# A change to a kernel

A Trainium2 kernel in raw Bass. Each change is traced through the code before it is run; then its result is given, and at the end why.

## The inputs

From the reference program:

~~~python
kernel_name = 'mk_hybrid_d2_jaxref_r8_5ebb2f'
~~~

The reference program's inputs, by name, type and shape:

~~~text
L0_attn_a_x: float32 [4, 512, 128]
L0_attn_a_w_qkv: float32 [128, 384]
L0_attn_a_b_qkv: float32 [384]
L0_attn_a_w_out: float32 [128, 128]
L0_attn_a_b_out: float32 [128]
L0_attn_a_w1_rpe: float32 [1, 32]
L0_attn_a_b1_rpe: float32 [32]
L0_attn_a_w2_rpe: float32 [32, 16]
L0_attn_a_b2_rpe: float32 [16]
L0_attn_b_Wq: float32 [128, 128]
L0_attn_b_Wk: float32 [128, 128]
L0_attn_b_Wv: float32 [128, 128]
L0_attn_b_Wo: float32 [128, 128]
L0_attn_b_bo: float32 [128]
L0_attn_b_gamma: float32 [128]
L0_attn_b_beta: float32 [128]
L0_ffn_gate_w: float32 [8, 128]
L0_ffn_w1: float32 [8, 128, 512]
L0_ffn_w2: float32 [8, 512, 128]
L1_attn_a_w_in: float32 [128, 512]
L1_attn_a_conv_w: float32 [256, 1, 4]
L1_attn_a_conv_b: float32 [256]
L1_attn_a_w_xproj: float32 [256, 32]
L1_attn_a_w_dt: float32 [256, 256]
L1_attn_a_b_dt: float32 [256]
L1_attn_a_A_log: float32 [256, 16]
L1_attn_a_D: float32 [256]
L1_attn_a_w_out: float32 [256, 128]
L1_attn_a_ln_g: float32 [128]
L1_attn_a_ln_b: float32 [128]
L1_attn_b_Wq: float32 [128, 128]
L1_attn_b_Wk: float32 [128, 128]
L1_attn_b_Wv: float32 [128, 128]
L1_attn_b_Wb: float32 [128, 4]
L1_attn_b_conv_q: float32 [128, 1, 4]
L1_attn_b_conv_k: float32 [128, 1, 4]
L1_attn_b_conv_v: float32 [128, 1, 4]
L1_attn_b_g: float32 [32]
L1_attn_b_Wo: float32 [128, 128]
L1_ffn_gate_weight: float32 [32, 128]
L1_ffn_gate_bias: float32 [32]
L1_ffn_w_gate: float32 [32, 128, 64]
L1_ffn_w_up: float32 [32, 128, 64]
L1_ffn_w_down: float32 [32, 64, 128]
L1_ffn_shared_w_gate: float32 [128, 64]
L1_ffn_shared_w_up: float32 [128, 64]
L1_ffn_shared_w_down: float32 [64, 128]
L1_ffn_anchor_w_gate: float32 [16, 128, 32]
L1_ffn_anchor_w_up: float32 [16, 128, 32]
L1_ffn_anchor_w_down: float32 [16, 32, 128]
~~~

## The kernel

This version passes the check below. Parts that the changes do not touch are left out, as marked.

~~~python
from contextlib import ExitStack
import concourse.bass as bass
from concourse import mybir
F32 = mybir.dt.float32
F32R = mybir.dt.float32r
BF16 = mybir.dt.bfloat16
I32 = mybir.dt.int32
ALU = mybir.AluOpType
ACT = mybir.ActivationFunctionType
AX_X = mybir.AxisListType.X
P = 128
B, T, D = 4, 512, 128
NT = B * T // P
TPB = T // P
# ... lines 15 to 23 left out
        self.ident = self.sb("ident", [P, P])
        self.ident16 = self.sb("ident16", [P, P], BF16)
        self.eps = self.sb("eps", [P, 1])
        self.bank = [ctx.enter_context(nc.psum_tensor(f"bank{i}", [P, 512], F32)) for i in range(8)]
    def sb(self, name, shape, dt=F32, ctx=None):
        return (ctx or self.ctx).enter_context(self.nc.sbuf_tensor(name, shape, dt))
    def sem(self, name):
        s = self.nc.alloc_semaphore(name=name)
        self.own.append(s)
        return s
# ... lines 34 to 38 left out
    def __init__(self, eng, sem, waited=None):
        self.eng, self.sem, self.n, self.base, self.waited = eng, sem, 0, 0, waited
# ... lines 41 to 51 left out
def bcast(ap, *dims):
    return bass.AP(ap.tensor, ap.offset, [ap.ap[0], *dims])
class Norm:
# ... lines 55 to 81 left out
    def normalise(self, dve, link):
# ... lines 83 to 85 left out
        for j in range(NT):
            dve.tensor_scalar(k.xn[:, j, :], k.x[:, j, :], self.mv[:, j, 0:1], self.rstd[:, j:j + 1],
                              ALU.subtract, ALU.mult).then_inc(self.xn_ready, 1)
    def tensor(self, pe, src=None, ready=None):
        k = self.k
        src = k.xn if src is None else src
# ... lines 92 to 97 left out
    def scalar_copy(self, act):
        k = self.k
        for g in range(B):
            act.wait_ge(self.turned, g + 1)
            act.activation(k.xnT[:, g * T:(g + 1) * T], k.bank[g][:], ACT.Copy).then_inc(self.xnT_ready, 1)
def layer_attention(k, tag, w_qkv, b_qkv, w_out, b_out, w1_rpe, b1_rpe, w2_rpe, b2_rpe):
    nc = k.nc
    HID, H = w2_rpe.shape
    HD = D // H
    PARTS = 8
    LIVE = 6 * HD
# ... lines 109 to 114 stand in the diff
    VW = 32
    STEPS = 8
    LAG = 11
    LAST = GROUPS * STEPS
    RING1, RING2, NPT, NSLOT = 3, 3, 8, 3
    PRODUCTS = [(0, 0), (0, 1), (1, 0), (1, 1), (0, 2), (2, 0)]
    with ExitStack() as ctx:
        def sb(name, shape, dt=F32):
            return k.sb(f"{tag}_{name}", shape, dt, ctx)
        def sem(name):
            return k.sem(f"{tag}_{name}")
# ... lines 126 to 130 left out
        w1c = sb("w1c", [HID, 1])
        b1c = sb("b1c", [HID, 1])
# ... lines 133 to 149 stand in the diff
        part = sb("part", [P, 2, 3, NT, D], BF16)
        stack = sb("stack", [P, NSLOT, 2, TPB, GH, PARTS, HD], BF16)
        qkT = sb("qkT", [P, NSLOT, 2, 2, T], BF16)
        qmT = sb("qmT", [P, 2, 2, T], BF16)
# ... lines 154 to 158 left out
        mag = probT[0:HID, 2:4, :].rearrange("p a t -> p (a t)")
        curve = rel[0:H]
# ... lines 161 to 166 stand in the diff
        loaded_bias, loaded_parts = [sem("loaded_bias0"), sem("loaded_bias1")], [sem("loaded_parts0"), sem("loaded_parts1")]
        order, pool_order, act_order = sem("order"), sem("pool_order"), sem("act_order")
        rel_ready, curve_turned, curve_ready, curve_split, curve_stored = (
            sem("rel_ready"), sem("curve_turned"), sem("curve_ready"), sem("curve_split"), sem("curve_stored"))
        turn_ready, ident_ready, reversed_done, xnR_ready = sem("turn_ready"), sem("ident_ready"), sem("reversed"), sem("xnR_ready")
# ... lines 172 to 174 left out
        scored, biased, scored_back, exped = sem("scored"), sem("biased"), sem("scored_back"), sem("exped")
        mixed, mixT_ready, mix_back, o_ready = sem("mixed"), sem("mixT_ready"), sem("mix_back"), sem("o_ready")
        o_turned, oT_ready, projected, added, x_ready = sem("o_turned"), sem("oT_ready"), sem("projected"), sem("added"), sem("x_ready")
        FIRST, END = -STEPS, (GROUPS - 1) * STEPS + 2 * LAG + 1
# ... lines 179 to 192 left out
        def _(sp):
# ... lines 194 to 199 left out
            sp.dma_start(wout[:], w_out).then_inc(loaded_w, 16)
# ... lines 201 to 221 stand in the diff
            link = Link(pool, pool_order)
            pool.iota(rel, [[1, SPAN]], base=1 - T, channel_multiplier=0, allow_small_or_imprecise_dtypes=True).then_inc(rel_ready, 1)
# ... lines 224 to 227 left out
            for slot in range(NSLOT):
# ... lines 229 to 234 left out
            pool.tensor_tensor(k.x[:], k.x[:], bcast(bout[:, 0:1], (0, NT), (1, D)), ALU.add).then_inc(x_ready, 1)
            def split(b):
                tiles = slice(b * TPB, (b + 1) * TPB)
                pool.wait_ge(qkv_ready, (b + 1) * TPB)
                for s in range(2):
                    whole, left = rest[:, 0, :, :], rest[:, 1, :, :]
# ... lines 241 to 248 left out
            for n in range(GROUPS + 1):
                if 0 < n < B:
                    split(n)
                if n < GROUPS:
                    g, b = n // B, n % B
                    tiles, columns = slice(b * TPB, (b + 1) * TPB), slice(g * GH * HD, (g + 1) * GH * HD)
                    if n >= NSLOT:
                        pool.wait_ge(turned, turn_place[n - NSLOT, 1, True] + 1)
                    for s in range(2):
                        for r, pair in enumerate(PRODUCTS):
                            last = pool.tensor_copy(stack[:, n % NSLOT, s, :, :, r, :], part[:, s, pair[s], tiles, columns].rearrange("p j (h d) -> p j h d", d=HD))
                    last.then_inc(stacked, 1)
                if n:
                    g, b = (n - 1) // B, (n - 1) % B
                    tiles, columns = slice(b * TPB, (b + 1) * TPB), slice(g * GH * HD, (g + 1) * GH * HD)
# ... lines 264 to 267 left out
        @block.scalar
# ... lines 269 to 275 stand in the diff
            act.wait_ge(loaded_r, 64)
            link(act.activation(mag, mag, ACT.Relu, bias=b1c[:, 0:1], scale=w1c[:, 0:1]))
            norm.scalar_copy(act)
            for i in range(2):
# ... lines 280 to 286 stand in the diff
                bank = k.bank[7][:].bitcast(BF16)
                if maxima:
                    act.activation(qmT[:, n % 2, hp, :], bank[:, 0:T], ACT.Copy).then_inc(copied, 1)
                else:
                    act.activation(qkT[:, n % NSLOT, hp, :, :].rearrange("p s t -> p (s t)"), bank, ACT.Copy).then_inc(copied, 1)
            def exp(u):
                act.wait_ge(scored_back, u + 1)
                if u >= NPT:
                    act.wait_ge(mixed, (u - NPT) // GH + 1)
                act.activation(probT[:, u % NPT, :], k.bank[3 + u % RING2][:], ACT.Exp).then_inc(exped, 1)
            for step in range(FIRST, END):
# ... lines 298 to 303 left out
                if n is not None:
# ... lines 305 to 307 left out
                    act.activation(mixT[:, n % 2, :], k.bank[6][:], ACT.Copy).then_inc(mixT_ready, 1)
            for g in range(B):
                act.wait_ge(o_turned, g + 1)
                act.activation(oT[:, g * T:(g + 1) * T], k.bank[g][:], ACT.Copy).then_inc(oT_ready, 1)
        @block.vector
        def _(dve):
# ... lines 314 to 320 left out
            dve.tensor_tensor(mag, mag, side, ALU.mult).then_inc(side_ready, 1)
# ... lines 322 to 325 left out
            def split_first_batch():
                dve.wait_ge(qkv_ready, TPB)
                for s in range(2):
                    left = rest[:, s, :, :]
                    for i in range(3):
                        src = qk[:, 0:TPB, s, :] if i == 0 else left
                        last = dve.tensor_copy(part[:, s, i, 0:TPB, :], src)
                        if i < 2:
                            link(last)
                            link(dve.tensor_tensor(left, src, part[:, s, i, 0:TPB, :], ALU.subtract))
# ... lines 336 to 338 left out
            for t in range(NT):
# ... lines 340 to 344 left out
                dve.scalar_tensor_tensor(qk[:, t, 0, :], ps[:, 0:D], SCALE, bqkv[:, 0:D], ALU.mult, ALU.add)
# ... lines 346 to 352 stand in the diff
                n, r, e = u // (2 * STEPS), u // 2 % STEPS, u % 2
                hp, j = r // TPB, r % TPB
# ... lines 355 to 357 left out
                first = bcast(bias[:, n // B % 2, 2 * hp + e, T - P + j * P:T - P + j * P + 1], (-P, TPB), (1, P))
                dve.tensor_tensor_reduce(out=neg[:, u % 2, :].rearrange("p (c i) -> p c i", i=P), in0=k.bank[u % RING1][:].rearrange("p (c i) -> p c i", i=P),
                                         in1=first, scale=-1.0, scalar=3e38, op0=ALU.add, op1=ALU.min,
                                         accum_out=nmax[:, n % 2, hp, j, e:e + 1]).then_inc(biased, 1)
            def lay_maxima(n, hp):
                dve.wait_ge(biased, (2 * n + hp + 1) * STEPS)
                if n or hp:
                    dve.wait_ge(m_ready, 2 * n + hp)
                src, slots = nmax[:, n % 2, hp, :, :], stack[:, n % NSLOT, 0, :, 2 * hp:2 * hp + 2, :, 0]
# ... lines 367 to 369 left out
            for step in range(END):
                n, r = step // STEPS, step % STEPS
                if step < LAST:
                    if r == 0 and n % B == 0:
                        dve.wait_ge(loaded_bias[n // B % 2], 16 * (n // B // 2 + 1))
# ... lines 375 to 381 left out
                if n is not None:
# ... lines 383 to 389 left out
                    dve.tensor_tensor(dst, ov[:, :, :, 0:HD], rsum[:].unsqueeze(3).to_broadcast([P, TPB, GH, HD]), ALU.mult).then_inc(o_ready, 1)
# ... lines 391 to 396 left out
        def _(pe):
            pe.wait_ge(act_order, 1)
            for i in range(2):
                pe.matmul(k.bank[4 + i][0:H, :], w2[:], mag[:, i * T:(i + 1) * T], start=True, stop=True).then_inc(curve_turned, 1)
# ... lines 401 to 408 left out
            for t in range(NT):
# ... lines 410 to 412 left out
                    pe.wait_ge(qkv_ready, t - 3)
# ... lines 414 to 420 stand in the diff
                if maxima:
                    pe.wait_ge(m_ready, 2 * n + hp + 1)
# ... lines 423 to 426 left out
                backs = sum(group_at(at, 2 * LAG) is not None for at in range(step))
# ... lines 428 to 435 left out
            def score(step):
                n, r = step // STEPS, step % STEPS
                hp, j = r // TPB, r % TPB
                if j == 0:
                    pe.wait_ge(copied, turn_place[n, hp, False] + 1)
                for e in range(2):
                    u, rows = 2 * step + e, slice(64 * e, 64 * e + LIVE)
                    if u >= RING1:
                        pe.wait_ge(biased, u - RING1 + 1)
                    pe.matmul(k.bank[u % RING1][:], qkT[rows, n % NSLOT, hp, 0, j * P:(j + 1) * P], qkT[rows, n % NSLOT, hp, 1, :],
                              start=True, stop=True).then_inc(scored, 1)
            def score_back(at):
                n, r = at // STEPS, at % STEPS
                c, hp = r // 2, r % 2
# ... lines 450 to 466 stand in the diff
                    pe.wait_ge(v1_ready, n + 1)
                    if n:
                        pe.wait_ge(mixT_ready, n)
                for h in range(GH):
                    last = pe.matmul(k.bank[6][VW * h:VW * (h + 1), :], v1[:, n % 2, c, h, :], probT[:, (n * 2 * STEPS + GH * c + h) % NPT, :],
                                     start=(c == 0), stop=(c == TPB - 1), tile_position=(0, VW * h))
# ... lines 473 to 503 left out
def layer_moe_experts(k, tag, gate_w, w1, w2):
    nc = k.nc
    E, F = w1.shape[0], w1.shape[2]
# ... lines 507 to 509 left out
    R = B * E
    assert CAP == P and CAP % 8 == 0 and E % 2 == 0 and FT == B
    with ExitStack() as ctx:
        def sb(name, shape, dt=F32):
            return k.sb(f"{tag}_{name}", shape, dt, ctx)
        def sem(name):
            return k.sem(f"{tag}_{name}")
# ... lines 517 to 526 left out
        rows = sb("rows", [R, 2, T])
# ... lines 528 to 545 left out
        loaded_w = [sem("loaded_w0"), sem("loaded_w1")]
# ... lines 547 to 557 left out
        def _(sp):
            sp.dma_start(gw[:], gate_w).then_inc(loaded_gw, 16)
            sp.sem_inc(w_used, 2)
            with sp.Fori(0, E // 2) as i:
                for s in range(2):
                    sp.wait_ge(w_used, i * 2 + s + 1)
                    sp.dma_start(w1s[:, s, :], w1[bass.ds(i * 2 + s, 1), :, :].rearrange("e d f -> d (e f)")).then_inc(loaded_w[s], 16)
# ... lines 565 to 567 left out
        def _(pool):
# ... lines 569 to 573 left out
            for i in range(2):
                pool.wait_ge(part_made, i + 1)
                pool.tensor_tensor(left[:], k.xn[:] if i == 0 else left[:], xpart[:, i, :, :], ALU.subtract).then_inc(part_taken, 1)
            pool.wait_ge(slots_ready, 1)
            with pool.Fori(0, E // 2) as i:
                for s in range(2):
                    pool.wait_ge(pick_used, i * 2 + s + 1)
                    pool.tensor_copy(own[:, s, :], slots[:, bass.ds(i * 2 + s, 1), :].rearrange("p e j -> p (e j)")).then_inc(own_ready, 1)
# ... lines 582 to 743 left out
def layer_linear_attention(k, tag, Wq, Wk, Wv, Wo, bo, gamma, beta):
    nc = k.nc
    with ExitStack() as ctx:
        def sb(name, shape, dt=F32):
            return k.sb(f"{tag}_{name}", shape, dt, ctx)
        def sem(name):
            return k.sem(f"{tag}_{name}")
# ... lines 751 to 773 left out
        loaded_w = sem("loaded_w")
# ... lines 775 to 782 left out
        def _(sp):
            for dst, src in ((wqv[:, 0:D], Wq), (wqv[:, D:2 * D], Wv), (wk[:], Wk), (wo[:], Wo)):
                sp.dma_start(dst, src).then_inc(loaded_w, 16)
            for dst, src in ((bov, bo), (gam, gamma), (bet, beta)):
                sp.dma_start(dst[:], src.partition_broadcast(P)).then_inc(loaded_w, 16)
        @block.gpsimd
        def _(pool):
# ... lines 790 to 792 left out
            pool.tensor_tensor(xb[:], k.xn[:], bcast(bov[:, 0:1], (0, NT), (1, D)), ALU.add).then_inc(pool_order, 1)
            pool.tensor_tensor(k.x[:], k.x[:], bcast(bet[:, 0:1], (0, NT), (1, D)), ALU.add).then_inc(pool_order, 1)
        @block.scalar
        def _(act):
            norm.scalar_sqrt(act)
            norm.scalar_copy(act)
            for t in range(NT):
                act.wait_ge(qmax_ready, t + 1)
                act.wait_ge(v_ready, t + 1)
                act.activation(qe[:, t, :], k.bank[4 + t % 2][:, 0:D], ACT.Exp, bias=nqmax[:, t:t + 1], accum_out=qsum[:, t:t + 1]).then_inc(qe_ready, 1)
            for b in range(B):
                act.wait_ge(kmax_ready, b + 1)
                act.activation(keT[:, b, :], k.bank[6 + b % 2][:], ACT.Exp, bias=nkmax[:, b:b + 1], accum_out=ksum[:, b:b + 1]).then_inc(ke_ready, 1)
            for b in range(B):
                act.wait_ge(q_turned, b + 1)
                act.activation(qeT[:, b, :], k.bank[2 + b % 2][:], ACT.Copy).then_inc(qT_copied, 1)
# ... lines 809 to 896 left out
def layer_scan(k, tag, w_in, conv_w, conv_b, w_xproj, w_dt, b_dt, A_log, Dskip, w_out, ln_g, ln_b):
    nc = k.nc
    DI, N = A_log.shape
    TAPS = conv_w.shape[2]
    C = DI // P
    G2 = 4 // C
# ... lines 903 to 908 stand in the diff
        def sem(name):
            return k.sem(f"{tag}_{name}")
        norm = Norm(k, tag, ctx)
        both = sb("both", [P, 2, NT])
# ... lines 913 to 916 left out
        win = sb("win", [D, 2 * DI])
# ... lines 918 to 924 stand in the diff
        z2 = sb("z2", [P, NT, D])
        xp = sb("xp", [P, C, B, TAPS - 1 + T])
        xc = sb("xc", [P, C, B, T])
# ... lines 928 to 941 stand in the diff
        bc_done, bc_ready, dt_done, dt_ready, soft_ready = sem("bc_done"), sem("bc_ready"), sem("dt_done"), sem("dt_ready"), sem("soft_ready")
        dtx_ready, skip_ready = sem("dtx_ready"), sem("skip_ready")
        bT_done, bT_ready, dtx_turned, diag_ready, pushed = sem("bT_done"), sem("bT_ready"), sem("dtx_turned"), sem("diag_ready"), sem("pushed")
# ... lines 945 to 954 stand in the diff
            sp.dma_start(win[:], w_in).then_inc(loaded_w, 16)
            sp.dma_start(cw[:], conv_w.rearrange("(c p) a k -> p c (a k)", p=P)).then_inc(loaded_w, 16)
# ... lines 957 to 964 stand in the diff
            sp.dma_start(lngb[:, 1:2], ln_b.rearrange("(d a) -> d a", a=1)).then_inc(loaded_w, 16)
        @block.gpsimd
        def _(pool):
# ... lines 968 to 995 stand in the diff
                act.wait_ge(norm.turned, g + 1)
                act.activation(k.xnT[:, g * T:(g + 1) * T], k.bank[g][:], ACT.Identity, bias=lngb[:, 1:2], scale=lngb[:, 0:1])\
                   .then_inc(norm.xnT_ready, 1)
            def silu(b):
                for c in range(C):
                    act.wait_ge(conv_ready, b * C + c + 1)
                    act.activation(xc[:, c, b, :], xc[:, c, b, :], ACT.Silu).then_inc(xc_ready, 1)
            act.wait_ge(pool_order, 1)
            for b in range(B):
                for m in range(2 * C):
# ... lines 1006 to 1008 left out
                    if m < C:
                        act.activation(xp[:, m, b, TAPS - 1:], bank[:], ACT.Copy).then_inc(xz_copied, 1)
# ... lines 1011 to 1013 left out
                    silu(b - 1)
# ... lines 1015 to 1021 stand in the diff
                    link(act.activation(dtx[:, c, b, :], k.bank[i % 4][:], ACT.Abs, bias=cols[:, 1, c:c + 1]))
                    act.activation(dtx[:, c, b, :], dtx[:, c, b, :], ACT.Exp, scale=-1.0).then_inc(dt_ready, 1)
            act.wait_ge(dt_ready, C * B)
            for c in range(C):
                act.activation(dtx[:, c, :, :], dtx[:, c, :, :], ACT.Ln, bias=1.0).then_inc(soft_ready, 1)
# ... lines 1027 to 1046 stand in the diff
            for t in range(NT):
                last = dve.bn_stats(norm.stats[:, t, :], k.x[:, t, :])
# ... lines 1049 to 1056 left out
            for t in range(NT):
                dve.tensor_scalar(z2[:, t, :], k.x[:, t, :], norm.mv[:, t, 0:1], both_rstd[:, 1, t:t + 1],
                                  ALU.subtract, ALU.mult).then_inc(z2_ready, 1)
            dve.tensor_scalar(grow[:], both_rstd[:, 0, :], 1.0, None, ALU.add)
            dve.scalar_tensor_tensor(shift[:], norm.mv[:, :, 0], -1.0, both_rstd[:, 0, :], ALU.mult, ALU.mult).then_inc(shift_ready, 1)
            dve.wait_ge(loaded_w, 16 * (NW + 1))
            dve.wait_ge(pool_order, 1)
            for b in range(B):
                for c in range(C):
                    dve.wait_ge(xz_copied, b * 2 * C + c + 1)
                    link(dve.tensor_scalar(xc[:, c, b, :], xp[:, c, b, 0:T], cw[:, c, 0:1], cols[:, 0, c:c + 1], ALU.mult, ALU.add))
                    for j in range(1, TAPS):
                        last = dve.scalar_tensor_tensor(xc[:, c, b, :], xp[:, c, b, j:j + T], cw[:, c, j:j + 1], xc[:, c, b, :], ALU.mult, ALU.add)
                        if j < TAPS - 1:
# ... lines 1071 to 1084 stand in the diff
                link(dve.tensor_tensor(dt_[:, c, :, :], dt_[:, c, :, :], dtx[:, c, :, :], ALU.add))
                dve.tensor_tensor(dtx[:, c, :, :], dt_[:, c, :, :], xc[:, c, :, :], ALU.mult).then_inc(dtx_ready, 1)
            dve.wait_ge(bT_done, 1)
            dve.wait_ge(dtx_ready, C)
            for c in range(C):
                dve.tensor_scalar(xc[:, c, :, :], xc[:, c, :, :], cols[:, 2, c:c + 1], None, ALU.mult).then_inc(skip_ready, 1)
            for b in range(B):
                dve.wait_ge(dtx_turned, b * C + 2)
                dve.tensor_copy(dtxT[:, b * TPB:(b + 1) * TPB, 1, :], k.bank[b * C + 1][:].rearrange("p (j d) -> p j d", d=P)).then_inc(dtxT_ready[1], 1)
            def scan(q):
                i = q % UN
                dve.wait_ge(keep_ready, q + 1)
                dve.wait_ge(pushed, q + 1)
                if q >= UN:
# ... lines 1099 to 1110 stand in the diff
                    c, b = i % C, g * G2 + i // C
                    dve.tensor_tensor(zs[:, c, b, :], zs[:, c, b, :], k.bank[i][:], ALU.mult).then_inc(gated, 1)
            for q in range(UNITS):
                scan(q)
                if q % Q == GATE_AT and q > Q:
                    gate(q // Q - 1)
                if q:
                    weigh(q - 1)
            weigh(UNITS - 1)
            gate(B // G2 - 1)
# ... lines 1121 to 1126 left out
        def _(pe):
            norm.tensor(pe, z2, z2_ready)
            pe.wait_ge(loaded_w, 16 * (NW + 1))
# ... lines 1130 to 1135 left out
                    pe.matmul(k.bank[4 + i % 4][:], win[:, m * P:(m + 1) * P], k.xnT[:, b * T:(b + 1) * T], start=True, stop=True).then_inc(xz_done, 1)
            pe.wait_ge(xz_copied, 2 * C * B)
# ... lines 1138 to 1144 stand in the diff
                    if i >= 4:
                        pe.wait_ge(gated, i - 3)
# ... lines 1147 to 1157 stand in the diff
            pe.wait_ge(bT_ready, 1)
            for b in range(B):
                for c in range(C):
# ... lines 1161 to 1195 stand in the diff
                for i in range(UN):
# ... lines 1197 to 1211 stand in the diff
            pe.wait_ge(gated, C * B + C * B)
# ... lines 1213 to 1218 left out
def layer_moe_tokens(k, tag, gate_weight, gate_bias, w_gate, w_up, w_down, s_gate, s_up, s_down, a_gate, a_up, a_down):
    nc = k.nc
    E, I = w_gate.shape[0], w_gate.shape[2]
# ... lines 1222 to 1225 left out
    ET, AT = E * I // P, L * AI // P
# ... lines 1227 to 1232 left out
    RING, LAG = 3, 2
    U = B * TILES
    with ExitStack() as ctx:
        def sb(name, shape, dt=F32):
            return k.sb(f"{tag}_{name}", shape, dt, ctx)
        def sem(name):
            return k.sem(f"{tag}_{name}")
# ... lines 1240 to 1255 left out
        sc, cw, rest = (k.xnT[:, i * T:(i + 1) * T].rearrange("p (j e) -> p j e", e=E) for i in range(3))
        masked, low, work, work1 = (k.xn[:, i * TPB:(i + 1) * TPB, :].rearrange("p a (b e) -> p (a b) e", e=E) for i in range(4))
# ... lines 1258 to 1274 left out
        spread = sb("spread", [P, (ET + AT) * P], BF16)
# ... lines 1276 to 1283 left out
        loaded_gw, loaded_early, loaded_in, loaded_w = sem("loaded_gw"), sem("loaded_early"), sem("loaded_in"), sem("loaded_w")
# ... lines 1285 to 1295 left out
        NE, NI, NW = 4, 2, 3
# ... lines 1297 to 1400 left out
        def _(dve):
# ... lines 1402 to 1468 left out
            def add_acc(c):
                dve.wait_ge(acc_turned, c + 1)
                xc = k.x[:, c * TPB:(c + 1) * TPB, :].rearrange("p j d -> p (j d)")
# ... lines 1472 to 1571 left out
def layer_delta(k, tag, Wq, Wk, Wv, Wb, conv_q, conv_k, conv_v, g, Wo):
    nc = k.nc
    H = Wb.shape[1]
# ... lines 1575 to 1579 left out
    with ExitStack() as ctx:
        def sb(name, shape, dt=F32):
            return k.sb(f"{tag}_{name}", shape, dt, ctx)
        def sem(name):
            return k.sem(f"{tag}_{name}")
# ... lines 1585 to 1620 left out
        loaded_w = sem("loaded_w")
# ... lines 1622 to 1633 left out
        NW = 5 + 3 + H
# ... lines 1635 to 1818 left out
        def _(pe):
# ... lines 1820 to 1849 left out
            for n in range(2 * B):
# ... lines 1851 to 1854 left out
                for j in range(TPB):
                    src = (kb[:, b, j * P:(j + 1) * P], s3[:, 2, b, j * P:(j + 1) * P])[i]
# ... lines 1857 to 1929 left out
def build(nc, a, out):
    with ExitStack() as ctx:
        k = Core(nc, ctx)
        x_loaded, made = k.sem("x_loaded"), k.sem("made")
        with nc.Block() as block:
            @block.sync
            def _(sp):
                sp.dma_start(k.x[:], a["L0_attn_a_x"].rearrange("b (j p) d -> p (b j) d", p=P)).then_inc(x_loaded, 16)
                sp.wait_ge(x_loaded, 16)
            @block.gpsimd
            def _(pool):
                link = Link(pool, made)
                link(pool.memset(k.eps[:], LN_EPS))
                pool.memset(k.ident16[:], 0.0)
                link(pool.memset(k.ident[:], 0.0))
                for m in (k.ident, k.ident16):
                    pool.affine_select(out=m[:], in_=m[:], compare_op=ALU.not_equal, fill=1.0,
                                       base=0, pattern=[[-1, P]], channel_multiplier=1)
        l0a = [a[f"L0_attn_a_{n}"] for n in ("w_qkv", "b_qkv", "w_out", "b_out", "w1_rpe", "b1_rpe", "w2_rpe", "b2_rpe")]
        l0f = [a[f"L0_ffn_{n}"] for n in ("gate_w", "w1", "w2")]
        l0b = [a[f"L0_attn_b_{n}"] for n in ("Wq", "Wk", "Wv", "Wo", "bo", "gamma", "beta")]
        l1a = [a[f"L1_attn_a_{n}"] for n in ("w_in", "conv_w", "conv_b", "w_xproj", "w_dt", "b_dt", "A_log", "D", "w_out",
                                             "ln_g", "ln_b")]
        l1b = [a[f"L1_attn_b_{n}"] for n in ("Wq", "Wk", "Wv", "Wb", "conv_q", "conv_k", "conv_v", "g", "Wo")]
        l1f = [a[f"L1_ffn_{n}"] for n in ("gate_weight", "gate_bias", "w_gate", "w_up", "w_down", "shared_w_gate", "shared_w_up",
                                          "shared_w_down", "anchor_w_gate", "anchor_w_up", "anchor_w_down")]
        layers = [("la", layer_attention, l0a), ("lb", layer_moe_experts, l0f), ("lc", layer_linear_attention, l0b),
                  ("ld", layer_moe_experts, l0f), ("le", layer_scan, l1a), ("lf", layer_moe_tokens, l1f),
                  ("lg", layer_delta, l1b), ("lh", layer_moe_tokens, l1f)]
        for n in PHASES:
            tag, layer, args = layers[n]
            k.next_layer()
            layer(k, tag, *args)
        k.next_layer()
        stored = k.sem("stored")
        with nc.Block() as block:
            @block.sync
            def _(sp):
                sp.dma_start(out.rearrange("b (j p) d -> p (b j) d", p=P), k.x[:]).then_inc(stored, 16)
                sp.wait_ge(stored, 16)
# ... lines 1970 to 1993 left out
~~~

## The check

Each version is built for the chip and then run in the instruction-level simulator with its race detector on. The run must end, and the outputs must be finite and agree with the reference within bounds. A version can fail by a data race, a semaphore race, a deadlock, NaN or inf, wrong values, a read of memory that it has not written, or a refusal by the build. The simulator fills memory that was never written with NaN and refuses most reads of bytes that still belong to an earlier tile.

## Change 1, to the kernel above

~~~diff
--- before.py
+++ after.py
@@ -109,6 +109,8 @@
     SCALE = float(HD) ** -0.5
     SPAN = 2 * T
     WIDE = 2 * T - P
+    CG = 32
+    LONG = 2 * T - CG
     GH = 4
     NG = H // GH
     GROUPS = NG * B
@@ -133,17 +135,14 @@
         w2 = sb("w2", [HID, H])
         b2c = sb("b2c", [H, 1])
         turn = sb("turn", [P, P])
-        ident_r = sb("ident_r", [P, P], F32R)
+        spread = sb("spread", [3 * CG, CG], BF16)
         scratch = nc.dram_tensor(f"{tag}_scratch", [H, SPAN], F32)
-        scratch_high = nc.dram_tensor(f"{tag}_scratch_high", [H, SPAN], F32)
-        scratch_low = nc.dram_tensor(f"{tag}_scratch_low", [H, SPAN], F32)
+        scratch_parts = nc.dram_tensor(f"{tag}_scratch_parts", [3, H, SPAN], BF16)
         table = sb("table", [P, 2, NT * 2 * D])
         bias = table[:, :, 0:GH * WIDE].rearrange("p s (h w) -> p s h w", w=WIDE)
         qk = table[:, 1, :].rearrange("p (t s d) -> p t s d", s=2, d=D)
-        bias_high = sb("bias_high", [P, 2, GH, WIDE], F32R)
-        bias_low = sb("bias_low", [P, 2, GH, WIDE], F32R)
-        curve_high = bias_high[0:H, 1, :, :].rearrange("p h w -> p (h w)")[:, 0:SPAN]
-        curve_low = bias_low[0:H, 1, :, :].rearrange("p h w -> p (h w)")[:, 0:SPAN]
+        bias_parts = sb("bias_parts", [3 * CG, 2, GH, LONG], BF16)
+        curve_parts = bias_parts[0:H, 1, :, :].rearrange("p h w -> p (h w)")[:, 0:3 * SPAN].rearrange("p (i s) -> p i s", s=SPAN)
         v = k.xn
         v1 = sb("v1", [P, 2, TPB, GH, VW])
         rest = sb("rest", [P, 2, TPB, D])
@@ -161,6 +160,7 @@
         xnR = probT[:, 4:8, :].rearrange("p a t -> p (a t)")
         mixT = sb("mixT", [P, 2, T])
         side = mixT[0:HID, :, :].rearrange("p a t -> p (a t)")
+        curve_left = side[0:H]
         rsum = sb("rsum", [P, TPB, GH])
         o, oT = k.xn, k.xnT
         loaded_w, loaded_r = sem("loaded_w"), sem("loaded_r")
@@ -201,21 +201,21 @@
             sp.dma_start(bout[:], b_out.partition_broadcast(P)).then_inc(loaded_w, 16)
             sp.wait_ge(curve_ready, 2)
             sp.dma_start(scratch[:, :], curve).then_inc(curve_stored, 16)
-            sp.wait_ge(curve_split, 2)
-            sp.dma_start(scratch_high[:, :], curve_high.bitcast(F32)).then_inc(curve_stored, 16)
-            sp.dma_start(scratch_low[:, :], curve_low.bitcast(F32)).then_inc(curve_stored, 16)
-            sp.wait_ge(curve_stored, 48)
+            sp.wait_ge(curve_split, 4)
+            sp.dma_start(scratch_parts.rearrange("i h s -> h i s"), curve_parts).then_inc(curve_stored, 16)
+            sp.wait_ge(curve_stored, 32)
             for g in range(NG):
                 if g == 1:
                     sp.wait_ge(parts_made, 2 + B - 1)
                 if g >= 2:
                     sp.wait_ge(biased, (g - 1) * B * 2 * STEPS)
-                src = [bass.AP(d, g * GH * SPAN, [[1, P], [SPAN, GH], [1, WIDE]]) for d in (scratch, scratch_high, scratch_low)]
-                sp.dma_start(bias[:, g % 2, :, :], src[0]).then_inc(loaded_bias[g % 2], 16)
+                whole = bass.AP(scratch, g * GH * SPAN, [[1, P], [SPAN, GH], [1, WIDE]])
+                sp.dma_start(bias[:, g % 2, :, :], whole).then_inc(loaded_bias[g % 2], 16)
                 if g >= 2:
                     sp.wait_ge(scored_back, (g - 1) * B * 2 * STEPS)
-                sp.dma_start(bias_high[:, g % 2, :, :].bitcast(F32), src[1]).then_inc(loaded_parts[g % 2], 16)
-                sp.dma_start(bias_low[:, g % 2, :, :].bitcast(F32), src[2]).then_inc(loaded_parts[g % 2], 16)
+                for i in range(3):
+                    part_i = bass.AP(scratch_parts, (i * H + g * GH) * SPAN, [[1, CG], [SPAN, GH], [1, LONG]])
+                    sp.dma_start(bias_parts[i * CG:(i + 1) * CG, g % 2, :, :], part_i).then_inc(loaded_parts[g % 2], 16)
         @block.gpsimd
         def _(pool):
             k.clear_past()
@@ -269,7 +269,9 @@
         def _(act):
             link = Link(act, act_order)
             norm.scalar_sqrt(act)
-            act.activation(ident_r[:], k.ident[:], ACT.Copy).then_inc(ident_ready, 1)
+            for i in range(3):
+                at = slice(i * CG, (i + 1) * CG)
+                act.activation(spread[at, :], k.ident16[at, at], ACT.Copy).then_inc(ident_ready, 1)
             act.wait_ge(side_ready, 1)
             act.activation(mag, mag, ACT.Ln, bias=1.0).then_inc(logd, 1)
             act.wait_ge(side_ready, 2)
@@ -280,7 +282,9 @@
                 act.wait_ge(curve_turned, i + 1)
                 act.activation(curve[:, i * T:(i + 1) * T], k.bank[4 + i][0:H, :], ACT.Identity, bias=b2c[:, 0:1]).then_inc(curve_ready, 1)
             act.wait_ge(curve_ready, 2)
-            act.activation(curve_high, curve, ACT.Copy).then_inc(curve_split, 1)
+            act.activation(curve_parts[:, 0, :], curve, ACT.Copy).then_inc(curve_split, 1)
+            act.wait_ge(curve_split, 2)
+            act.activation(curve_parts[:, 1, :], curve_left, ACT.Copy).then_inc(curve_split, 1)
             def copy_turn(step):
                 n, hp, maxima = turn_at[step]
                 act.wait_ge(turned, turn_place[turn_at[step]] + 1)
@@ -346,7 +350,10 @@
                 dve.tensor_tensor(qk[:, t, 1, :], ps[:, D:2 * D], bqkv[:, D:2 * D], ALU.add).then_inc(qkv_ready, 1)
                 if t == 0:
                     dve.wait_ge(curve_split, 1)
-                    dve.tensor_tensor(curve_low, curve, curve_high.bitcast(F32), ALU.subtract).then_inc(curve_split, 1)
+                    dve.tensor_tensor(curve_left, curve, curve_parts[:, 0, :], ALU.subtract).then_inc(curve_split, 1)
+                if t == 2:
+                    dve.wait_ge(curve_split, 3)
+                    dve.tensor_tensor(curve_parts[:, 2, :], curve_left, curve_parts[:, 1, :], ALU.subtract).then_inc(curve_split, 1)
                 if t == TPB - 1:
                     split_first_batch()
             def reduce_max(u):
@@ -414,7 +421,7 @@
                 pe.matmul(k.bank[4 + t % 4][:, 0:D], k.xnT[:, t * P:(t + 1) * P], wqkv[:, 0:D], start=True, stop=True)
                 pe.matmul(k.bank[4 + t % 4][:, D:3 * D], xnR[:, t * P:(t + 1) * P], wqkv[:, D:3 * D], start=True, stop=True).then_inc(qkv_done, 1)
             pe.wait_ge(qkv_ready, NT)
-            pe.wait_ge(ident_ready, 1)
+            pe.wait_ge(ident_ready, 3)
             def turn_parts(step):
                 n, hp, maxima = turn_at[step]
                 place = turn_place[turn_at[step]]
@@ -450,17 +457,19 @@
                 if r < 2:
                     pe.wait_ge(copied, turn_place[n, hp, True] + 1)
                 if r == 0 and n % B == 0:
-                    pe.wait_ge(loaded_parts[n // B % 2], 32 * (n // B // 2 + 1))
+                    pe.wait_ge(loaded_parts[n // B % 2], 48 * (n // B // 2 + 1))
                 for e in range(2):
                     u, rows = 2 * at + e, slice(64 * e, 64 * (e + 1))
                     if u >= RING2:
                         pe.wait_ge(exped, u - RING2 + 1)
-                    pe.matmul(k.bank[3 + u % RING2][:], qkT[rows, n % NSLOT, hp, 1, c * P:(c + 1) * P], qmT[rows, n % 2, hp, :], start=True, stop=False)
+                    pe.matmul(k.bank[3 + u % RING2][:], qkT[rows, n % NSLOT, hp, 1, c * P:(c + 1) * P], qmT[rows, n % 2, hp, :], start=True, stop=True)
                 for e in range(2):
                     u, w0 = 2 * at + e, T - P - c * P
-                    pe.matmul(k.bank[3 + u % RING2][:], ident_r[:], bias_high[:, n // B % 2, 2 * hp + e, w0:w0 + T], start=False, stop=False)
-                    pe.matmul(k.bank[3 + u % RING2][:], ident_r[:], bias_low[:, n // B % 2, 2 * hp + e, w0:w0 + T], start=False, stop=True)\
-                        .then_inc(scored_back, 1)
+                    for i in range(P // CG):
+                        w = w0 + i * CG
+                        last = pe.matmul(k.bank[3 + u % RING2][i * CG:(i + 1) * CG, :], spread[:], bias_parts[:, n // B % 2, 2 * hp + e, w:w + T],
+                                         start=False, stop=True, skip_group_check=True, tile_position=(0, i * CG))
+                    last.then_inc(scored_back, 1)
             def mix(n, c):
                 pe.wait_ge(exped, n * 2 * STEPS + GH * (c + 1))
                 if c == 0:
@@ -903,6 +912,11 @@
     UN = G2 * C
     Q = N * UN
     UNITS = (B // G2) * Q
+    NW = 12
+    LAG, GATE_AT, PAIRS, DIAGS = 3, 3, 3, 4
+    def unit(q):
+        g, k2, v = q // Q, q % Q // (2 * UN), q % (2 * UN)
+        return g, v // (2 * C), v // 2 % C, 2 * k2 + v % 2
     with ExitStack() as ctx:
         def sb(name, shape, dt=F32):
             return k.sb(f"{tag}_{name}", shape, dt, ctx)
@@ -918,7 +932,7 @@
         cw = sb("cw", [P, C, TAPS])
         cols = sb("cols", [P, 3, C])
         lngb = sb("lngb", [D, 2])
-        wx2 = sb("wx2", [P, C, 2, 2 * N])
+        wx3 = sb("wx3", [P, C, 3, 2 * N])
         wdt = sb("wdt", [P, C, DI])
         wout = sb("wout", [P, C, D])
         A = sb("A", [P, C, N])
@@ -928,14 +942,17 @@
         zs = sb("zs", [P, C, B, T])
         dt_ = sb("dt", [P, C, B, T])
         dtx = sb("dtx", [P, C, B, T])
-        bc = sb("bc", [2 * 2 * N, B, T], F32R)
-        spread = sb("spread", [2 * 2 * N, N, P], F32R)
+        bc = sb("bc", [3 * 2 * N, B, T], BF16)
+        rest = sb("rest", [3 * 2 * N, 2, T])
+        mid = sb("mid", [3 * 2 * N, 2, T], BF16)
+        rows_b = sb("rows_b", [2 * N, B, T])
+        spread = sb("spread", [3 * 2 * N, N, P], BF16)
         keep = sb("keep", [P, B, T])
         bT = sb("bT", [P, NT, N])
         dtxT = sb("dtxT", [P, NT, C, P])
-        diag = sb("diag", [P, 2, G2 * TPB, P])
+        diag = sb("diag", [P, DIAGS, TPB, P])
         h = sb("h", [P, B, T])
-        hc = sb("hc", [P, 2, UN, T])
+        hc = sb("hc", [P, PAIRS, 2, T])
         loaded_w = sem("loaded_w")
         order, pool_order, act_order = sem("order"), sem("pool_order"), sem("act_order")
         z2_ready, xz_done, xz_copied, conv_ready, xc_ready = sem("z2_ready"), sem("xz_done"), sem("xz_copied"), sem("conv_ready"), sem("xc_ready")
@@ -945,10 +962,9 @@
         dtxT_ready = [sem("dtxT_by_act"), sem("dtxT_by_dve")]
         c_done, keep_ready = sem("c_done"), sem("keep_ready")
         spread_ready, shift_ready, bc_high, paired = sem("spread_ready"), sem("shift_ready"), sem("bc_high"), sem("paired")
+        rows_ready, rest_ready, mid_ready = sem("rows_ready"), sem("rest_ready"), sem("mid_ready")
         scanned, hc_ready, summed, gated = sem("scanned"), sem("hc_ready"), sem("summed"), sem("gated")
         out_done, added, x_ready = sem("out_done"), sem("added"), sem("x_ready")
-        NW = 11
-        LAG, GATE_AT = 3, 5
         block = ctx.enter_context(nc.Block())
         @block.sync
         def _(sp):
@@ -957,8 +973,8 @@
             for i, v in enumerate((conv_b, b_dt, Dskip)):
                 sp.dma_start(cols[:, i, :], v.rearrange("(c p) -> p c", p=P), allow_slow_non_contiguous=True).then_inc(loaded_w, 16)
             sp.dma_start(A[:], A_log.rearrange("(c p) n -> p c n", p=P)).then_inc(loaded_w, 16)
-            for r in range(2):
-                sp.dma_start(wx2[:, :, r, :], w_xproj.rearrange("(c p) n -> p c n", p=P)).then_inc(loaded_w, 16)
+            for r in range(3):
+                sp.dma_start(wx3[:, :, r, :], w_xproj.rearrange("(c p) n -> p c n", p=P)).then_inc(loaded_w, 16)
             sp.dma_start(wdt[:], w_dt.rearrange("(c p) n -> p c n", p=P)).then_inc(loaded_w, 16)
             sp.dma_start(wout[:], w_out.rearrange("(c p) n -> p c n", p=P)).then_inc(loaded_w, 16)
             sp.dma_start(lngb[:, 0:1], ln_g.rearrange("(d a) -> d a", a=1)).then_inc(loaded_w, 16)
@@ -968,28 +984,33 @@
             k.clear_past()
             link = Link(pool, pool_order)
             link(pool.memset(xp[:, :, :, 0:TAPS - 1], 0.0))
-            def pair_up(r):
-                for i in range(UN):
-                    pool.wait_ge(hc_ready, (2 * r + 1) * UN + i + 1)
-                    pool.tensor_tensor(hc[:, 0, i, :], hc[:, 0, i, :], hc[:, 1, i, :], ALU.add).then_inc(paired, 1)
+            def pair_up(p):
+                pool.wait_ge(hc_ready, 2 * p + 2)
+                pool.tensor_tensor(hc[:, p % PAIRS, 0, :], hc[:, p % PAIRS, 0, :], hc[:, p % PAIRS, 1, :], ALU.add).then_inc(paired, 1)
+            def build(d):
+                g, bb, _, n = unit(d // 2 * 2 * C + d % 2)
+                if d >= DIAGS:
+                    pool.wait_ge(pushed, (d // 2 - 1) * 2 * C)
+                b = g * G2 + bb
+                column = bT[:, b * TPB:(b + 1) * TPB, n].unsqueeze(2).to_broadcast([P, TPB, P])
+                pool.tensor_tensor(diag[:, d % DIAGS, :, :], bcast(k.ident[:, 0:1], (0, TPB), (1, P)), column, ALU.mult).then_inc(diag_ready, 1)
             pool.wait_ge(bT_ready, 1)
-            for m in range(UNITS // UN):
-                g, n = m // N, m % N
-                if m >= 2:
-                    pool.wait_ge(pushed, (m - 1) * UN)
-                column = bT[:, g * G2 * TPB:(g + 1) * G2 * TPB, n].unsqueeze(2).to_broadcast([P, G2 * TPB, P])
-                pool.tensor_tensor(diag[:, m % 2, :, :], bcast(k.ident[:, 0:1], (0, G2 * TPB), (1, P)), column, ALU.mult).then_inc(diag_ready, 1)
-                if m >= 3 and m % 2:
-                    pair_up((m - 3) // 2)
-            pair_up(UNITS // UN // 2 - 1)
+            for d in range(DIAGS):
+                build(d)
+            for blk in range(UNITS // (2 * C)):
+                pair_up(2 * blk)
+                for d in (2 * blk + DIAGS, 2 * blk + DIAGS + 1):
+                    if d < UNITS // C:
+                        build(d)
+                pair_up(2 * blk + 1)
         @block.scalar
         def _(act):
             link = Link(act, act_order)
             act.wait_ge(norm.var_ready, 1)
             act.activation(both_std[:], both[:], ACT.Sqrt).then_inc(norm.std_ready, 1)
-            for i in range(2):
+            for i in range(3):
                 rows = slice(2 * N * i, 2 * N * (i + 1))
-                act.activation(spread[rows, :, :], k.ident[rows, 2 * N * i + N:2 * N * (i + 1)].unsqueeze(2).to_broadcast([2 * N, N, P]), ACT.Copy)\
+                act.activation(spread[rows, :, :], k.ident16[rows, 2 * N * i + N:2 * N * (i + 1)].unsqueeze(2).to_broadcast([2 * N, N, P]), ACT.Copy)\
                    .then_inc(spread_ready, 1)
             act.wait_ge(loaded_w, 16 * (NW + 1))
             for g in range(B):
@@ -1015,7 +1036,11 @@
             silu(B - 1)
             for b in range(B):
                 act.wait_ge(bc_done, b + 1)
-                act.activation(bc[:, b, :], k.bank[4 + b][0:4 * N, :], ACT.Copy).then_inc(bc_high, 1)
+                act.activation(bc[:, b, :], k.bank[4 + b][0:6 * N, :], ACT.Copy).then_inc(bc_high, 1)
+                act.activation(rows_b[:, b, :], k.bank[4 + b][0:2 * N, :], ACT.Copy).then_inc(rows_ready, 1)
+                act.wait_ge(rest_ready, b + 1)
+                act.activation(bc[2 * N:4 * N, b, :], rest[2 * N:4 * N, b % 2, :], ACT.Copy)
+                act.activation(mid[4 * N:6 * N, b % 2, :], rest[4 * N:6 * N, b % 2, :], ACT.Copy).then_inc(mid_ready, 1)
                 for c in range(C):
                     i = b * C + c
                     act.wait_ge(dt_done, i + 1)
@@ -1027,20 +1052,20 @@
             link(act.activation(A[:].rearrange("p c n -> p (c n)"), A[:].rearrange("p c n -> p (c n)"), ACT.Exp))
             link(act.activation(A[:].rearrange("p c n -> p (c n)"), A[:].rearrange("p c n -> p (c n)"), ACT.Copy, scale=-1.0))
             act.wait_ge(bT_done, 1)
-            act.activation(bT[:].rearrange("p t n -> p (t n)"), k.bank[4][:, 0:NT * N], ACT.Copy).then_inc(bT_ready, 1)
+            act.activation(bT[:], k.bank[4][:].rearrange("p (t n) -> p t n", n=2 * N)[:, :, 0:N], ACT.Copy).then_inc(bT_ready, 1)
             for b in range(B):
                 act.wait_ge(dtx_turned, b * C + 1)
                 act.activation(dtxT[:, b * TPB:(b + 1) * TPB, 0, :], k.bank[b * C][:].rearrange("p (j d) -> p j d", d=P), ACT.Copy)\
                    .then_inc(dtxT_ready[0], 1)
             act.wait_ge(shift_ready, 1)
             for q in range(UNITS):
-                g, n, i = q // Q, q % Q // UN, q % UN
+                g, bb, c, n = unit(q)
                 if UN <= q < UN + NT:
                     t = q - UN
                     act.activation(k.x[:, t, :], k.x[:, t, :], ACT.Identity, bias=shift[:, t:t + 1], scale=grow[:, t:t + 1]).then_inc(x_ready, 1)
                 if q >= UN:
                     act.wait_ge(scanned, q - UN + 1)
-                act.activation(keep[:, i, :], dt_[:, i % C, g * G2 + i // C, :], ACT.Exp, scale=A[:, i % C, n:n + 1]).then_inc(keep_ready, 1)
+                act.activation(keep[:, q % UN, :], dt_[:, c, g * G2 + bb, :], ACT.Exp, scale=A[:, c, n:n + 1]).then_inc(keep_ready, 1)
         @block.vector
         def _(dve):
             link = Link(dve, order)
@@ -1071,14 +1096,15 @@
                             link(last)
                     last.then_inc(conv_ready, 1)
             for b in range(B):
-                low = slice(2 * N, 4 * N)
                 dve.wait_ge(bc_high, b + 1)
-                dve.tensor_tensor(bc[low, b, :], k.bank[4 + b][low, :], bc[low, b, :].bitcast(F32), ALU.subtract).then_inc(bc_ready, 1)
+                dve.tensor_tensor(rest[:, b % 2, :], k.bank[4 + b][0:6 * N, :], bc[:, b, :], ALU.subtract).then_inc(rest_ready, 1)
                 for c in range(C):
                     i = b * C + c
                     dve.wait_ge(dt_done, i + 1)
                     dve.wait_ge(dt_ready, i + 1)
                     dve.tensor_scalar(dt_[:, c, b, :], k.bank[i % 4][:], cols[:, 1, c:c + 1], 0.0, ALU.add, ALU.max).then_inc(gated, 1)
+                dve.wait_ge(mid_ready, b + 1)
+                dve.tensor_tensor(bc[4 * N:6 * N, b, :], rest[4 * N:6 * N, b % 2, :], mid[4 * N:6 * N, b % 2, :], ALU.subtract).then_inc(bc_ready, 1)
             dve.wait_ge(gated, C * B)
             for c in range(C):
                 dve.wait_ge(soft_ready, c + 1)
@@ -1099,12 +1125,13 @@
                     dve.wait_ge(hc_ready, q - UN + 1)
                 dve.tensor_tensor_scan(h[:, i, :], keep[:, i, :], k.bank[4 + q % 2][:], 0.0, ALU.mult, ALU.add).then_inc(scanned, 1)
             def weigh(q):
-                m, i = q // UN, q % UN
+                _, _, _, n = unit(q)
+                p = q // 2
                 dve.wait_ge(scanned, q + 1)
-                dve.wait_ge(c_done, q // C + 1)
-                if m >= 2:
-                    dve.wait_ge(paired if m % 2 else summed, (m // 2 - 1) * UN + i + 1)
-                dve.tensor_tensor(hc[:, m % 2, i, :], h[:, i, :], k.bank[6 + i // C][:], ALU.mult).then_inc(hc_ready, 1)
+                dve.wait_ge(c_done, q // (2 * C) * 2 + n % 2 + 1)
+                if p >= PAIRS:
+                    dve.wait_ge(paired if n % 2 else summed, p - PAIRS + 1)
+                dve.tensor_tensor(hc[:, p % PAIRS, n % 2, :], h[:, q % UN, :], k.bank[6 + n % 2][:], ALU.mult).then_inc(hc_ready, 1)
             def gate(g):
                 dve.wait_ge(summed, (g + 1) * Q // 2)
                 for i in range(UN):
@@ -1138,7 +1165,7 @@
             for b in range(B):
                 pe.wait_ge(xc_ready, (b + 1) * C)
                 for c in range(C):
-                    last = pe.matmul(k.bank[4 + b][0:2 * 2 * N, :], wx2[:, c, :, :].rearrange("p r n -> p (r n)"), xc[:, c, b, :], start=(c == 0), stop=(c == C - 1))
+                    last = pe.matmul(k.bank[4 + b][0:3 * 2 * N, :], wx3[:, c, :, :].rearrange("p r n -> p (r n)"), xc[:, c, b, :], start=(c == 0), stop=(c == C - 1))
                 last.then_inc(bc_done, 1)
                 for m in range(C):
                     i = b * C + m
@@ -1147,11 +1174,11 @@
                     for c in range(C):
                         last = pe.matmul(k.bank[i % 4][:], wdt[:, c, m * P:(m + 1) * P], xc[:, c, b, :], start=(c == 0), stop=(c == C - 1))
                     last.then_inc(dt_done, 1)
-            pe.wait_ge(bc_ready, B)
+            pe.wait_ge(rows_ready, B)
+            pe.wait_ge(rest_ready, B)
             for t in range(NT):
                 b, j = t // TPB, t % TPB
-                for c in range(C):
-                    last = pe.matmul(k.bank[4][:, t * N:(t + 1) * N], xc[:, c, b, j * P:(j + 1) * P], wx2[:, c, 0, 0:N], start=(c == 0), stop=(c == C - 1))
+                last = pe.transpose(k.bank[4][:, t * 2 * N:(t + 1) * 2 * N], rows_b[:, b, j * P:(j + 1) * P], k.ident[0:2 * N, 0:2 * N])
             last.then_inc(bT_done, 1)
             pe.wait_ge(gated, C * B)
             pe.wait_ge(dtx_ready, C)
@@ -1161,35 +1188,33 @@
                     for j in range(TPB):
                         last = pe.transpose(k.bank[b * C + c][:, j * P:(j + 1) * P], dtx[:, c, b, j * P:(j + 1) * P], k.ident[:])
                     last.then_inc(dtx_turned, 1)
-            pe.wait_ge(spread_ready, 2)
+            pe.wait_ge(spread_ready, 3)
+            pe.wait_ge(bc_ready, B)
             pe.wait_ge(skip_ready, C)
             for ready in dtxT_ready:
                 pe.wait_ge(ready, B)
             def push(q):
-                g, i = q // Q, q % UN
-                if i == 0:
-                    pe.wait_ge(diag_ready, q // UN + 1)
+                g, bb, c, n = unit(q)
+                d = q // (2 * C) * 2 + n % 2
+                pe.wait_ge(diag_ready, d + 1)
                 if q >= 2:
                     pe.wait_ge(scanned, q - 1)
                 for j in range(TPB):
-                    t = (g * G2 + i // C) * TPB + j
-                    last = pe.matmul(k.bank[4 + q % 2][:, j * P:(j + 1) * P], dtxT[:, t, i % C, :], diag[:, q // UN % 2, i // C * TPB + j, :],
+                    last = pe.matmul(k.bank[4 + q % 2][:, j * P:(j + 1) * P], dtxT[:, (g * G2 + bb) * TPB + j, c, :], diag[:, d % DIAGS, j, :],
                                      start=True, stop=True)
                 last.then_inc(pushed, 1)
-            def spread_c(r):
-                m, bb = r // G2, r % G2
-                g, n = m // N, m % N
-                if r >= G2:
-                    pe.wait_ge(hc_ready, (r - G2 + 1) * C)
-                pe.matmul(k.bank[6 + bb][:], spread[:, n, :], bc[:, g * G2 + bb, :], start=True, stop=True).then_inc(c_done, 1)
-            def accumulate(r):
-                i = r % UN
-                pe.wait_ge(paired, r + 1)
-                pe.matmul(k.bank[i][:], k.ident[:], hc[:, 0, i, :], start=False, stop=False, skip_group_check=True).then_inc(summed, 1)
+            def spread_c(d):
+                g, bb, _, n = unit(d // 2 * 2 * C + d % 2)
+                if d >= 2:
+                    pe.wait_ge(hc_ready, (d // 2 - 1) * 2 * C + 2 * C - 2 + n % 2 + 1)
+                pe.matmul(k.bank[6 + n % 2][:], spread[:, n, :], bc[:, g * G2 + bb, :], start=True, stop=True).then_inc(c_done, 1)
+            def accumulate(p):
+                pe.wait_ge(paired, p + 1)
+                pe.matmul(k.bank[p % UN][:], k.ident[:], hc[:, p % PAIRS, 0, :], start=False, stop=False, skip_group_check=True).then_inc(summed, 1)
             def accumulate_at(step):
                 q = step - LAG
-                if q >= 0 and q // UN % 2:
-                    accumulate(q // UN // 2 * UN + q % UN)
+                if q >= 0 and q % 2:
+                    accumulate(q // 2)
             def open_sums(g):
                 if g:
                     pe.wait_ge(gated, C * B + g * UN)
@@ -1197,15 +1222,15 @@
                     pe.matmul(k.bank[i][:], k.ident[:], xc[:, i % C, g * G2 + i // C, :], start=True, stop=False, skip_group_check=True)
             push(0)
             push(1)
-            for r in range(G2):
-                spread_c(r)
+            for d in range(2):
+                spread_c(d)
             for q in range(UNITS):
                 if q + 2 < UNITS:
                     push(q + 2)
                 if q == 0 or q % Q == GATE_AT + 1 and q > Q:
                     open_sums(q // Q)
-                if q % C == C - 1 and q // C + G2 < UNITS // C:
-                    spread_c(q // C + G2)
+                if q >= 2 * C and q % (2 * C) < 2:
+                    spread_c(q // (2 * C) * 2 + q % (2 * C))
                 accumulate_at(q)
             for step in range(UNITS, UNITS + LAG):
                 accumulate_at(step)
~~~

### Trace

1. The diff, in order.
 - Attention constants: CG=32, LONG=992.
 - Buffers: `spread` [96,32] replaces `ident_r`; `scratch_parts` and `bias_parts` (bf16, three parts) replace the high/low pairs; `curve_left` aliases `side`, hence `mixT`.
 - SP: `curve_split` 4, `curve_stored` 32, three loads per group on `loaded_parts`.
 - ACT and DVE: `spread` copies and the three-way split. PE: `ident_ready` 3, parts wait 48, four column-tile matmuls per bank 3 to 5.
 - Scan: NW=12, `unit`, PAIRS=3, DIAGS=4, `wx3`, bf16 `bc`, `rest`, `mid`, `rows_b`, new `spread`, `diag`, `hc`; three new semaphores.
 - Pool `pair_up`/`build`; ACT, DVE and PE split of banks 4 to 7; B transposes into bank 4; reindexed `push`, `spread_c`, `accumulate`, `weigh`.

2. Curve split: does the semaphore circle close? ACT writes part 0 (count 1). DVE at t=0 waits 1, writes `curve_left` (2). ACT waits 2, writes part 1 (3). DVE at t=2 waits 3, writes part 2 (4). SP waits 4. ACT needs nothing from DVE past t=0, so there is no cycle. `curve_left` overwrites `side` after `tensor_tensor(mag, mag, side, ALU.mult)`, and the curve itself depends on that product; `mixT` is next written in the step loop. Closed.

3. DRAM and the slot-1 alias. With 8 parts filling a 64-row half, HD=8 and H=16. `curve_parts` takes 3*1024=3072 of 4*992=3968 elements. SP stores it and waits `curve_stored` 32 before any load, so the g=1 load cannot overwrite it early. A source row runs from r to r+991, at most 1022, inside SPAN. Per group `loaded_parts` gains 48, and the PE waits 48, then 96 for the slot's second group, which SP issues only after `scored_back`. Closed.

4. Bias matmuls. Tile i reads columns from w0+32i, at most 384+96+512=992=LONG. Row r of each part holds curve[r+w], so partition 32i+r gets p+w0+x, the same as before. The 96-row stationary holds three identities and sums the parts. The preceding `start=True` matmul covers all four quadrants, so the `start=False` writes add. Outputs start at 0/32/64/96, agreeing with `tile_position=(0, i * CG)`; all begin at row 0, so they are column tiles, which may share a bank. `last.then_inc` is sound because matmuls complete in order. Closed.

5. Scan loads. DMAs: win 1, cw 1, cols 3, A 1, wx3 3, wdt 1, wout 1, lngb 2, total 13 = NW+1. Closed. Space, taking N=16, C=2: `wx3` +256, `bc` -4096, `rest` +4096, `mid` +2048, `rows_b` +8192, `spread` -4096, `diag` 0, `hc` -4096: net +2304 bytes. The visible buffers with x, xn, xnT and idents sum to about 198 KB against roughly 213 KB usable; left-out lines keep the sum from being exact.

6. Projection split, b=0. PE writes bank 4 rows 0:96 and increments `bc_done`. ACT then runs
 `act.activation(bc[:, b, :], k.bank[4 + b][0:6 * N, :], ACT.Copy).then_inc(bc_high, 1)` and immediately
 `act.activation(rows_b[:, b, :], k.bank[4 + b][0:2 * N, :], ACT.Copy).then_inc(rows_ready, 1)`.
 DVE runs `dve.wait_ge(bc_high, b + 1)`, then reads `k.bank[4 + b][0:6 * N, :]` into `rest`.
 Can the second ACT read overlap the DVE read? `bc_high` is incremented by the first ACT copy only. DVE never waits on `rows_ready`; its only printed wait is in the PE before the transposes. ACT waits `rest_ready` only after issuing the `rows_b` read. Nothing orders the two reads. They share bank 4, quadrant 0 (partitions 0 to 31).

7. Does it matter that both only read? The Trainium skill's PSUM page says two engines on one bank and quadrant at once collide, reads against reads included, ScalarE with VectorE among the measured pairs, and that colliding readers mostly get wrong data. The removed code had a single ACT read, and DVE's read waited for it through `bc_high`. The neighbouring pair on `k.bank[i % 4]` is also serialised: DVE waits `dt_ready`, raised after ACT's Abs read. The new `rows_b` read lacks such an edge at b=0, 1, 2 and 3.

8. The rest of the split: `bc[2N:4N]` is rewritten by ACT after `rest_ready`, so after DVE read it. `mid` and `rest` slots are reused at b+2, behind `mid_ready` and a later `rest_ready` raised in DVE order. Starts are 0, 32, 64. The transposes take [32,128] to [128,32], 16*32=512 columns fill bank 4, after `rows_ready` 4 and `rest_ready` 4. `bT` keeps the first N of each 32. Closed.

9. Main loop. UN=4, Q=64, UNITS=128. `unit(0..3)` gives c=0,0,1,1 and n=0,1,0,1. `build(4)` waits pushed 4, covering all pushes using `diag` slot 0. `hc` slot p%3: the even write waits summed p-2, the odd one paired p-2, so pair p-3 is finished. `spread_c(2)` waits `hc_ready` 3, after `weigh(2)`, the last reader of bank 6 for d=0.
 For deadlock at step 4: push(6) waits scanned 5, and scan(4) precedes `weigh(4)`, which is the first to need `c_done` 3. Accumulate(0) needs units 0 and 1 only. Closed.

10. Group change. `gate(0)` runs at q=67, waiting summed 32; accumulate(31) is PE step 66, needing `weigh(63)`. `open_sums(1)` at step 68 precedes accumulate(32) in that step. `weigh(68)` needs summed 32, `weigh(70)` needs 33 from step 68. The last accumulate, p=63, falls at step 130, inside UNITS+LAG. Closed.

11. Ranking. Schedule, arithmetic and counts close. The remaining fault is the unordered ACT/DVE pair on banks 4 to 7, quadrant 0, first met at b=0; ACT issues its second read immediately after the copy that raises `bc_high`, so overlap is the natural schedule. The doubt is whether the detector reports a pair of reads; the hardware rule counts it as a PSUM bank conflict. The forecast is a data race of that kind.

Verdict before the run: it fails with a data race (chance of passing: 42 in 100).

### Result

The version failed with a data race.

~~~text
PsumBankConflict: PSUM bank conflict (core 0): DVE READ(bank4) and the earlier Activation READ(bank4) both use PSUM bank 4, partitions 0-31, and nothing orders them: the earlier instruction is Activation instruction #518 and engine DVE is only synchronized with Activation instructions through #517.
Prior Instruction I-9061 : ACT Activation out=[dt.float32@le_rows_b_set:[[2048, 32], [1, 512]]] in=[dt.float32@bank4_set:[[512, 32], [1, 512]], 0, 1, 0] func=ActivationFunctionType.Copy  update:S[le_rows_ready]++1
Current Instruction I-9527 : DVE TensorTensor wait:S[le_bc_high]>=1 out=[dt.float32@le_rest_set:[[1024, 96], [1, 512]]] in=[dt.float32@bank4_set:[[512, 96], [1, 512]], dt.bfloat16@le_bc_set:[[2048, 96], [1, 512]]] op=AluOpType.subtract  update:S[le_rest_ready]++1
~~~

## Trying a fix

Steps 6 and 7 found this fault: Activation #518 is the `rows_b` read of bank 4, while DVE's `bc_high` wait covers only #517. DVE must also wait on `rows_ready`; inside the loop that one edge covers banks 4 to 7 and keeps both ACT copies.

~~~diff
--- before.py
+++ after.py
@@ -1098,4 +1098,5 @@
             for b in range(B):
                 dve.wait_ge(bc_high, b + 1)
+                dve.wait_ge(rows_ready, b + 1)
                 dve.tensor_tensor(rest[:, b % 2, :], k.bank[4 + b][0:6 * N, :], bc[:, b, :], ALU.subtract).then_inc(rest_ready, 1)
                 for c in range(C):
~~~

`rows_ready` rises once per batch, on the very read that collided, so count b + 1 orders DVE's read after it. ACT issues that copy before its `rest_ready` wait, so no cycle arises, and the next increment comes only after DVE has answered. No space or arithmetic changes. The risk left is a second fault in the later scan loop, which this stop hid; its printed counts close by hand. Chance of passing: 85 in 100.

The patched version passed the check.

The pass confirms that the added wait gives DVE the missing edge; the patched version was not run on a chip. The patch cures the fault: DVE's read now follows ACT's `rows_b` copy. It gives up only the overlap that collided. The older `bc_high` wait stays, though `rows_ready` rises later on the same engine. Another place to mend is ACT's side: raise `bc_high` on the `rows_b` copy, and let the PE wait on it.

## Why change 1 failed

The rule is the check's PSUM bank conflict, and the Trainium skill's PSUM page agrees: reads count too. Before the change ACT made one read of the bank here, and `bc_high` covered it. A chip would likely be harmed: ScalarE-read with VectorE-read of one bank and quadrant raised `PSUM_COLLISION` in the page's measurements, with wrong data; this kernel was not run there.

The trace in hindsight. Steps 6 and 7 decided it, and they hold: they name the message's pair, bank, quadrant and first trip, b=0. The message settles step 11's doubt: the detector does report a pair of reads.

Recounted: 13 loads equal NW+1; LONG is 1024-32=992 and 384+96+512=992; step 5's net is 256-4096+4096+2048+8192-4096-4096=2304 bytes, with N=16 agreeing with the message's 96 and 32 partitions, and C=2 with the two copies into `dtxT`, from `k.bank[b * C]` and `k.bank[b * C + 1]`.

Steps 2 to 5 and 8 to 10 found no second fault; the patched version shares that code, and its pass agrees in the simulator.

To carry over. When a change adds a second read of a PSUM bank on one engine, check that each of those reads is ordered, before or after, against any other engine's access to that bank and quadrant, even if both sides only read. A wait that counts only the first read does not cover the second.
